# A change to a kernel

A Trainium2 kernel in raw Bass. Each change is traced through the code before it is run; then its result is given, and at the end why.

## The inputs

From the reference program:

~~~python
kernel_name = 'mk_adaln_d1_jaxref_r8_2eb056'
~~~

The reference program's inputs, by name, type and shape:

~~~text
L0_attn_x: float32 [2, 1024, 128]
L0_attn_W_dq: float32 [128, 32]
L0_attn_W_uq: float32 [32, 128]
L0_attn_W_dkv: float32 [128, 32]
L0_attn_W_uk: float32 [32, 128]
L0_attn_W_uv: float32 [32, 128]
L0_attn_W_o: float32 [128, 128]
L0_ffn_Wr1: float32 [128, 32]
L0_ffn_br1: float32 [32]
L0_ffn_Wr2: float32 [32, 8]
L0_ffn_br2: float32 [8]
L0_ffn_Ws1: float32 [128, 512]
L0_ffn_bs1: float32 [512]
L0_ffn_Ws2: float32 [512, 128]
L0_ffn_bs2: float32 [128]
L0_ffn_We1: float32 [8, 128, 512]
L0_ffn_be1: float32 [8, 512]
L0_ffn_We2: float32 [8, 512, 128]
L0_ffn_be2: float32 [8, 128]
L0_c: float32 [2, 128]
L0_wmod: float32 [128, 768]
~~~

## The kernel

This version passes the check below. Parts that the changes do not touch are left out, as marked.

~~~python
from contextlib import ExitStack
import concourse.bass as bass
from concourse import mybir
ALU = mybir.AluOpType
ACT = mybir.ActivationFunctionType
AX_X = mybir.AxisListType.X
F32 = mybir.dt.float32
BF16 = mybir.dt.bfloat16
U32 = mybir.dt.uint32
I32 = mybir.dt.int32
P = 128
LOWEST = -3.0e38
ONES2 = 1.0019378662109375
EPS = 1e-5
HQ = 4
DK = 8
VW = 32
CROSS = 72
HALF = 512
QW = HQ * HALF
NBUF = 5
def max_units():
    out = []
    for c in range(2):
        for i in range(4 * c, 4 * c + 4):
            w = P * (i - 4 * c + 1)
            n = HALF // w if w < 384 else 1
            if c:
                out += [(c, i, h, 1, 0, HALF, False, 0) for h in range(HQ)]
            out += [(c, i, h, n, HALF * c, w, True, c) for h in range(0, HQ, n)]
    return out
def score_units():
    out = []
    for c in range(2):
        for j in range(4 * c + 4):
            q0 = max(HALF * c, P * j)
            w = HALF * (c + 1) - q0
            n = HALF // w if w < 384 else 1
            out += [(c, j, h, n, q0, w, P * j == q0) for h in range(0, HQ, n)]
    return out
MAXU = max_units()
SCORE = score_units()
# ... lines 43 to 84 left out
def attention_order(tasks):
# ... lines 86 to 95 left out
    def next_max():
        turn_due()
        if maxes:
# ... lines 99 to 101 left out
            if k in LAST_MAX:
                turns.append([SPLIT, (t, LAST_MAX.index(k))])
    for _ in range(AHEAD):
        next_max()
    for g in range(tasks * NU):
# ... lines 107 to 111 left out
        while group < tasks * NG:
# ... lines 113 to 117 left out
            for k in range(group % NG, group % NG + pair):
                order.append(("weigh", group // NG, k))
                if k in LAST_GROUP:
                    outs.append((g + OUT + (group // NG == tasks - 1), (group // NG, LAST_GROUP.index(k))))
# ... lines 122 to 124 left out
    while group < tasks * NG:
        order.append(("weigh", group // NG, group % NG))
        if group % NG in LAST_GROUP:
            outs.append((0, (group // NG, LAST_GROUP.index(group % NG))))
        group += 1
    order += [("out", *x) for _, x in outs[:-1]]
    order += [("begin", 0, 0), ("half", 3, 0), ("half", 3, 1), ("first", 0, 0), UPS[0], UPS[1]]
    for i in range(ROUTED):
# ... lines 133 to 135 left out
        if i in LISTS:
            order += [("list", LISTS[i][0], part) for part in LISTS[i][1]]
# ... lines 138 to 145 left out
def unit_banks(units, turned_out):
    last_of, held, prior = {}, [], []
    last, chain, ring = False, 0, 0
    after = units.index(turned_out)
    lent = None
    for a, (kind, t, k) in enumerate(units):
        last = last or kind == "half"
# ... lines 153 to 155 left out
        elif (kind, t, k) in SPARE_BANK:
            b = 4
        elif a > after:
# ... lines 159 to 171 left out
def adaln_layer(nc, x, cT, wmod, wdqT, wdkvT, wuq, wuk, wuv, wo, wr1, br1, wr2, br2,
                ws1, ws2, bs2, we1, we2, be2, b1T, out):
    B, S, C = x.shape
    assert (B, S, C) == (2, 1024, 128)
    NT = B * S // P
    NE = we1.shape[0]
    FF = ws1.shape[1]
    NF = FF // P
    NQ = 16 // HQ
    T = B * NQ
    ORDER = attention_order(T)
    AUX = [x for x in ORDER if x[0] not in NOT_IN_RING
           and (x[0] != "down" or x[2] == 3)]
    HELD, PRIOR, LAST_TURN, LOAN = unit_banks(AUX, ("turn", T - 1, 1))
    WIDE = next(NU * t + k for kind, t, k in ORDER[ORDER.index(("turn", T - 1, 1)):] if kind == "score")
    PLACE = {x: a for a, x in enumerate(AUX)}
    BY_ACT = [x for x in AUX if x in ON_ACT]
    BY_DVE = [x for x in AUX if x not in ON_ACT]
    LENT, BACK, task = {}, {}, None
    for kind, t, k in ORDER:
        if kind == "out" and k == 0:
            task = t
        elif (kind, t, k) in SPARE_BANK:
            LENT[kind, t, k] = task
            BACK[task + 1] = (kind, t, k)
# ... lines 197 to 203 stand in the diff
    SPARE = ROUTED - SLOTS * 2 // P
    ROWW = C + 1
    XR = 16
    ROWS = 16
    ROUND = 1.5 * 2 ** 23
    FREE = 8
    with ExitStack() as ctx:
        def sb(name, shape, dt):
            return ctx.enter_context(nc.sbuf_tensor(name, shape, dt))
        def sem(name):
            return ctx.enter_context(nc.semaphore(name))
        sc = ctx.enter_context(nc.psum_tensor("sc", [P, RING, 512], F32))
        mx = ctx.enter_context(nc.psum_tensor("mx", [P, RING, 512], F32))
        oacc = ctx.enter_context(nc.psum_tensor("oacc", [P, 2, 512], F32))
        aux = mx[:, 1:3, :]
        bank = [sc[:, 0, :], sc[:, 1, :], sc[:, 2, :], mx[:, 0, :]]
        unit = [(mx[:, 0, :], mx[:, 1, :], mx[:, 2, :], sc[:, 2, :], oacc[:, 0, :])[b] for b in HELD]
        x_sb = sb("x_sb", [P, NT, C], F32)
        cT_sb = sb("cT_sb", [P, B], F32)
        cs = sb("cs", [P, B], F32)
        csB = sb("csB", [P, B, P], F32)
        wmod_sb = sb("wmod_sb", [P, 6 * C], F32)
# ... lines 226 to 233 left out
        bg = sb("bg", [P, B, C], F32)
        b1_sb = sb("b1_sb", [P, (NE + 1) * NF], F32)
        ident = sb("ident", [P, P], F32)
        identb = sb("identb", [P, P], BF16)
        after = sb("after", [P, HQ, P], BF16)
        later = sb("later", [P, HALF], F32)
        masked = sb("masked", [P, 2, HALF], F32)
        iota8 = sb("iota8", [P, NE], F32)
        wqkv = sb("wqkv", [P, 3, C], F32)
        modT = sb("modT", [P, 6, B], F32)
        scl = sb("scl", [P, 2, B], F32)
        gB = sb("gB", [P, 2, B, C], F32)
        wog = sb("wog", [P, B, C], F32)
# ... lines 247 to 256 left out
        parts = sb("parts", [P, 2, 3, NT * P], BF16)
        valt = sb("valt", [P, NT, C], F32)
        S3 = sb("S3", [P, 3, 2, HQ * S], BF16)
        vb = sb("vb", [P, 2, 8, HQ, VW], F32)
        pr = sb("pr", [P, NBUF, HQ, HALF], F32)
        mxp = sb("mxp", [P, 2, 2, HQ, 4], F32)
        negm = sb("negm", [P, 2, HQ * 4], F32)
        negr = sb("negr", [P, 2, HQ * 4], F32)
        neg3 = sb("neg3", [P, 2, 3, HQ * 4], BF16)
        negT = sb("negT", [3 * HQ * 4, 2, P], BF16)
        osb = sb("osb", [P, 2, 512], F32)
        r1 = osb
        rden = sb("rden", [P, 2, 4, HQ], F32)
        attn = sb("attn", [P, NT, C], F32)
        xn = attn
        raw = [attn[:, 4 * k:4 * k + 4, :].rearrange("p n c -> p (n c)") for k in (2, 3)] + [
            hT[:, HALF * k:HALF * k + HALF] for k in range(2)]
        gsgn, gabs = (raw[k].rearrange("p (k b c) -> p k b c", k=2, b=B) for k in range(2))
        ones3 = pr[0:3, NBUF - 1, 0, 0:HALF // 2].bitcast(BF16)
        aT = [hT[:, 1024:1536], hT[:, 1536:2048], hT[:, 1536:2048], osb[:, 0, :]]
        sT = [[pr[:, c, f, :] for f in range(NF)] for c in range(4)]
        weights = S3[:, 0:2, :, :].rearrange("p s a n -> p (s a n)").bitcast(F32).rearrange("p (e n) -> p e n", e=NE)
        free = parts[:, :, :, :].rearrange("p a b n -> p (a b n)")
        yk = free[:, 0:4 * NT * C].bitcast(F32).rearrange("p (n k c) -> p n k c", k=2, c=C)
        late = S3[:, 2, :, :].rearrange("p a n -> p (a n)").bitcast(F32)
# ... lines 282 to 294 left out
        rowm = free[:, 6400:6400 + 4 * B * C].bitcast(F32).rearrange("p (k b c) -> p k b c", k=2, b=B)
# ... lines 296 to 308 left out
        place = sb("place", [P, 4, NE], F32)
        place1 = sb("place1", [P, 2, 4, NE], F32)
        rowi = sb("rowi", [P, 4, 2, 4], I32)
        at_e = sb("at_e", [P, NE + 1], F32)
        upto = sb("upto", [P, NE, NE], F32)
        numt = sb("numt", [P, max(TILES)], F32)
        full_e = sb("full_e", [P, NE], F32)
        more_e = sb("more_e", [P, NE], F32)
        below = sb("below", [P, NE, NE], F32)
        ends_e = sb("ends_e", [P, NE], F32)
        gap_e = sb("gap_e", [P, NE], F32)
        took_e = sb("took_e", [P, NE], F32)
        past = sb("past", [P, max(TILES), NE], F32)
        pastw = sb("pastw", [P, max(TILES), NE], F32)
        tile_e = sb("tile_e", [P, max(TILES)], F32)
        tile_q = sb("tile_q", [P, max(TILES)], F32)
        tile_i = sb("tile_i", [P, ROUTED], I32)
        tile_r = sb("tile_r", [P, ROUTED], I32)
        rowz = sb("rowz", [P, NE], I32)
        idle = sb("idle", [P, 256], F32)
        bcur = sb("bcur", [P, FREE, NF], F32)
        turned = sb("turned", [P, 2], F32)
# ... lines 331 to 341 stand in the diff
            shift_ready yk_in0 yk_in1 yk_in2 yk_in3 bg_ready chosen_ready rowmod_ready h2_ready
            xt_ready xt_done up_w down_w hid_ready y_done
            const_ready pad_ready chain_v chain_p chain_a cs_ready csb_ready comp_ready wqkv_ready mod_ready mod_done r1b_ready ones_ready
            var_ready std_ready xn_ready xT_ready hT_ready qk_ready hi_ready r1_ready mid_ready lo_ready lo1_ready
            v_ready v_done aux_ready aux_free negm_ready neg3_ready score_ready exp_done
            vb_ready pv_done o_done var2_ready
            xn2_ready gx_ready up_ready dn_ready acc_done y_ready wog_ready
            act_free rowm_ready gs_ready""".split()
        s = {n: sem(n) for n in names}
        x_in = [s[f"x_in{k}"] for k in range(4)]
        parts_out = [s["parts_out0"], s["parts_out1"]]
        s_in = [s[f"s_in{k}"] for k in range(3)]
        rows_in = [s[f"rows_in{k}"] for k in range(XR)]
        sent = [s[f"sent{k}"] for k in range(4)]
        y_stored = [s[f"y_stored{k}"] for k in range(ROWS)]
# ... lines 357 to 363 stand in the diff
            return (s["act_free"] if x in ON_ACT else s["aux_free"], FREED[x])
        def score_bank(g):
            return bank[(WIDE + (g - WIDE) % 4) % 3 if (g - WIDE) % 4 < 3 else 3] if g >= WIDE else bank[g % RING]
        def place_of(t):
# ... lines 368 to 377 stand in the diff
            def load_x(g):
                sp.dma_start(x_sb[:, 4 * g:4 * g + 4, :], xv[:, 4 * g:4 * g + 4, :]).then_inc(x_in[g], 16)
            load_x(0)
            for dst, src in ((wd_sb[:, 0, :], wdqT), (wd_sb[:, 1, :], wdkvT), (wu_sb[:, 0, :], wuq),
                             (wu_sb[:, 1, :], wuk), (wu_sb[:, 2, :], wuv)):
                sp.dma_start(dst, src).then_inc(s["wq_in"], 16)
            for g in range(1, 4):
                load_x(g)
            sp.dma_start(wo_sb[:, :], wo).then_inc(s["wo_in"], 16)
            sp.wait_ge(s["ones_ready"], 1)
            for r3 in range(3):
                sp.dma_start(S3[CROSS:CROSS + 3, r3, 0, :].rearrange("r (m n) -> r m n", n=HALF),
                             ones3.unsqueeze(1).broadcast_to([3, HQ * S // HALF, HALF])).then_inc(s["ones_out"], 16)
            def store_first(half):
                cols = slice(HALF * half, HALF * half + HALF)
# ... lines 393 to 433 stand in the diff
                sp.wait_ge(*freed(("turn", t, c)))
                sp.dma_start(S3[CROSS:CROSS + 3, r3, 1, QW * c:QW * c + QW].rearrange("r (s q) -> r s q", q=P),
                             negT[:, c, :]).then_inc(s["negrow"], 16)
# ... lines 437 to 448 stand in the diff
            for dst, src in ((wr1_sb[:, :], wr1), (br1_sb[:, :], br1), (wr2_sb[0:32, :], wr2),
                             (wr2_sb[32:33, :], br2),
                             (be2_sb[:, :, :], be2.unsqueeze(0).broadcast_to([P, NE, C])),
                             (bs2_sb[:, :], bs2.broadcast_to([P, C])),
                             (b1_sb[:, :], b1T), (sh_up[:, :], ws1),
                             (sh_dn[:, :, :], ws2.rearrange("(f p) c -> p f c", p=P))):
                sp.dma_start(dst, src).then_inc(s["w2_in"], 16)
            for t in range(1, T):
# ... lines 457 to 464 stand in the diff
            sp.dma_start(weights[:, :, 0:FF], we1.rearrange("e c f -> c e f")).then_inc(s["ew_in"], 16)
            for f in range(NF):
                sp.dma_start(weights[:, :, FF + C * f:FF + C * f + C],
                             we2.rearrange("e (f p) c -> f p e c", p=P)[f]).then_inc(s["ew_in"], 16)
            def load_rows(i):
                phase = max(p for p in range(3) if FIRST_TILE[p] <= i)
                if i == FIRST_TILE[phase]:
                    sp.wait_ge(s["list_ready"], phase + 1)
                    for g in range((0, 2, 3)[phase], phase + 2):
                        sp.wait_ge(sent[g], 16 * 8)
                    if phase == 2:
                        sp.wait_ge(s["filled"], 16 * (NE + 1))
                if i >= XR:
                    sp.wait_ge(y_stored[(i - XR) % ROWS], 16 * ((i - XR) // ROWS + 1))
                at = sp.value_load(tile_r[0:1, i:i + 1], min_val=0, max_val=P * (NE * REGION + SPARE - 1))
                sp.dma_start(xrow[:, i % XR, :], xd[bass.ds(at, P), :]).then_inc(rows_in[i % XR], 16)
            sp.wait_ge(s["blank_ready"], 1)
            sp.dma_start(xd[NE * REGION * P:, :].rearrange("(d p) c -> p d c", p=P),
                         junk[:, NE:, :]).then_inc(s["filled"], 16)
            for i in range(FIRST_TILE[2]):
                load_rows(i)
            sp.wait_ge(s["rowz_ready"], 1)
            for e in range(NE):
                at = sp.value_load(rowz[0:1, e:e + 1], min_val=0, max_val=P * (NE * REGION - 1))
                sp.dma_start(xd[bass.ds(at, P), :], junk[:, e, :]).then_inc(s["filled"], 16)
            for i in range(FIRST_TILE[2], ROUTED):
                load_rows(i)
            for j in range(ROWS):
                sp.wait_ge(y_stored[j], 16 * len(range(j, ROUTED, ROWS)))
            for g in range(4):
                sp.dma_start(yk[:, 4 * g:4 * g + 4, :, :],
# ... lines 496 to 498 left out
            for g in range(4):
                sp.wait_ge(s["y_ready"], g + 1)
                sp.dma_start(yv[:, 4 * g:4 * g + 4, :], yout[:, 4 * g:4 * g + 4, :]).then_inc(s["y_out"], 16)
            sp.wait_ge(s["y_out"], 64)
        @block.gpsimd
        def _(pool):
# ... lines 505 to 512 left out
            pool.tensor_copy(identb[:, :], ident[:, :]).then_inc(s["const_ready"], 1)
            chained(pool.memset(after[:, :, :], 0.0))
            pool.affine_select(out=after[:, :, :], in_=after[:, :, :], compare_op=ALU.is_ge, fill=LOWEST,
                               base=0, pattern=[[0, HQ], [1, P]], channel_multiplier=-1).then_inc(s["const_ready"], 1)
            chained(pool.memset(later[:, :], 0.0))
            pool.affine_select(out=later[:, HALF - P:HALF], in_=later[:, HALF - P:HALF], compare_op=ALU.is_ge,
# ... lines 519 to 525 left out
            def low(n, r):
                b, kq, half = QK[n]
                cols = slice(b * S + 512 * half, b * S + 512 * half + 512)
                pool.wait_ge(s["mid_ready"], n + 1)
                pool.tensor_tensor(parts[:, kq, 2, cols], r, parts[:, kq, 1, cols],
                                   ALU.subtract).then_inc(s["lo_ready"], 1)
                pool.wait_ge(*low_done(n))
            def residue(n):
                b, kq, half = QK[n]
                cols = slice(b * S + 512 * half, b * S + 512 * half + 512)
                pool.wait_ge(*freed(("proj", n, 0)))
                pool.wait_ge(s["hi_ready"], n + 1)
                pool.tensor_tensor(raw[n % 4], raw[n % 4], parts[:, kq, 0, cols],
# ... lines 539 to 542 left out
            chained(pool.memset(vb[:, :, :, :, DK:DK + 1], 1.0))
# ... lines 544 to 568 left out
            def values(t):
# ... lines 570 to 576 left out
                src = valt[:, 8 * b:8 * b + 8, HQ * DK * u:HQ * DK * u + HQ * DK]
                pool.tensor_copy(vb[:, t % 2, :, :, 0:DK],
                                 src.rearrange("p j (h d) -> p j h d", h=HQ)).then_inc(s["vb_ready"], 1)
            def second_rstd(g):
                ns = slice(4 * g, 4 * g + 4)
# ... lines 582 to 584 left out
            def refine(g):
                ns = slice(4 * g, 4 * g + 4)
# ... lines 587 to 593 left out
            def scaled_rows(g):
# ... lines 595 to 599 left out
                chained(pool.tensor_tensor(own[:, :, 0, 0:C], xn[:, 4 * g:4 * g + 4, :],
                                           rowm[:, 1, g // 2:g // 2 + 1, :].broadcast_to([P, 4, C]), ALU.mult))
                pool.iota(rowski[:, g % 2, :, :, C], pattern=[[2, 4], [1, 2]], base=8 * g, channel_multiplier=2 * NT)
            def second_rows(g):
                own = rowsk[:, g % 2, :, :, :]
                chained(pool.tensor_tensor(own[:, :, 1, 0:C], own[:, :, 0, 0:C],
                                           rowm[:, 0, g // 2:g // 2 + 1, :].broadcast_to([P, 4, C]), ALU.add))
            def first_rows(g):
                own = rowsk[:, g % 2, :, :, :]
                pool.tensor_tensor(own[:, :, 0, 0:C], own[:, :, 0, 0:C],
                                   rowm[:, 0, g // 2:g // 2 + 1, :].broadcast_to([P, 4, C]), ALU.add).then_inc(s["h2_ready"], 1)
# ... lines 611 to 614 left out
            def add_bias(g):
                b = g // 2
                tiles = slice(4 * g, 4 * g + 4)
                pool.tensor_tensor(x_sb[:, tiles, :], x_sb[:, tiles, :],
                                   bg[:, b:b + 1, :].broadcast_to([P, 4, C]), ALU.add).then_inc(s["x3_ready"], 1)
# ... lines 620 to 633 left out
            for kind, t, k in ORDER:
                if kind == "max" and k == 0 and t < 2:
                    values(t)
                elif kind == "max" and k in LAST_MAX:
                    split_max(t, LAST_MAX.index(k))
# ... lines 639 to 696 left out
        def _(act):
            act.dma_start(cT_sb[:, :], cT).then_inc(s["c_in"], 16)
            act.dma_start(wmod_sb[:, 0:2 * C], wmod[:, 0:2 * C]).then_inc(s["wm_in0"], 16)
            act.dma_start(wmod_sb[:, 2 * C:], wmod[:, 2 * C:]).then_inc(s["wm_in1"], 16)
            act.wait_ge(s["c_in"], 16)
# ... lines 702 to 713 left out
            def hi(n):
                b, kq, half = QK[n]
# ... lines 716 to 719 left out
                act.activation(parts[:, kq, 0, b * S + 512 * half:b * S + 512 * half + 512],
                               qk_bank[n % 3] if n < 4 else raw[n % 4], ACT.Copy).then_inc(s["hi_ready"], 1)
            def mid(n):
                b, kq, half = QK[n]
                if n < 4:
                    act.wait_ge(s["r1_ready"], n + 1)
                else:
                    act.wait_ge(s["r1b_ready"], n - 3)
                act.activation(parts[:, kq, 1, b * S + 512 * half:b * S + 512 * half + 512], r1[:, n % 2, :] if n < 4 else raw[n % 4],
                               ACT.Copy).then_inc(s["mid_ready"], 1)
            def v_out(g):
                act.wait_ge(s["v_ready"], g + 1)
                act.activation(
                    valt[:, 4 * g:4 * g + 4, :], bank[g].rearrange("p (n c) -> p n c", n=4),
                    ACT.Copy).then_inc(s["v_done"], 1)
            root(0)
            h_out(0)
            root(1)
            hi(0)
            hi(1)
            mid(0)
            mid(1)
            h_out(1)
# ... lines 743 to 748 stand in the diff
            v_out(1)
            def normalise(n):
                act.activation(xn[:, n, :], x_sb[:, n, :], ACT.Identity, bias=shift[:, n:n + 1], scale=rst[:, n:n + 1]
                               ).then_inc(s["xn_ready"], 1)
            act.wait_ge(s["shift_ready"], 1)
            for n in range(8, 16):
                normalise(n)
            h_out(2)
            h_out(3)
            def exps(t, k):
                c, j, h, n, q0, w, _ = SCORE[k]
                g = NU * t + k
                group = NG * t + GROUPS.index((c, j))
                if h == 0 and group >= NBUF:
                    act.wait_ge(s["pv_done"], group - NBUF + 1)
                act.wait_ge(s["score_ready"], g + 1)
                src = score_bank(g)[:, 0:n * w].rearrange("p (h n) -> p h n", h=n)
                at = q0 - HALF * c
                act.activation(pr[:, group % NBUF, h:h + n, at:at + w], src, ACT.Exp,
                               scale=float(DK) ** -0.5).then_inc(s["exp_done"], 1)
            def o_out(t, c):
                act.wait_ge(s["pv_done"], NG * t + LAST_GROUP[c] + 1)
                if t >= 1:
                    act.wait_ge(s["aux_ready"], PLACE["out", t - 1, c] + 1)
                for cols in ([slice(0, 256), slice(256, 512)] if (t, c) == (T - 1, 1) else [slice(0, 512)]):
                    act.activation(osb[:, c, cols], oacc[:, c, cols], ACT.Copy).then_inc(s["o_done"], 1)
# ... lines 775 to 803 left out
            def x_copy(i):
                act.wait_ge(s["xt_ready"], i + 1)
                act.activation(xTg[:, i % 2, :], mx[:, 1, 0:P], ACT.Copy).then_inc(s["xt_done"], 1)
# ... lines 807 to 816 left out
            for kind, t, k in ORDER:
# ... lines 818 to 833 left out
                elif kind == "weigh" and k in LAST_GROUP:
                    weighed.append((at + 1, (t, LAST_GROUP.index(k))))
# ... lines 836 to 847 left out
                elif kind == "begin":
                    o_out(*weighed.pop(0)[1])
                    x_copy(0)
                    act.wait_ge(s["w2_in"], 16 * 9)
# ... lines 852 to 872 left out
        def _(dve):
# ... lines 874 to 888 left out
            def aggregate(ns, done, behind=0):
# ... lines 890 to 896 left out
                dve.tensor_tensor(var[:, ns[0]:ns[-1] + 1], mv[:, ns[0]:ns[-1] + 1, 1], eps[:, ns[0]:ns[-1] + 1],
                                  ALU.add).then_inc(done, 1)
            def normalise(n, done):
                dve.tensor_scalar(xn[:, n, :], x_sb[:, n, :], mv[:, n, 0:1], rst[:, n:n + 1], ALU.subtract,
                                  ALU.mult).then_inc(done, 1)
            def residue(n):
                b, kq, half = QK[n]
# ... lines 904 to 906 left out
                dve.tensor_tensor(r1[:, n % 2, :], qk_bank[n % 3],
                                  parts[:, kq, 0, b * S + 512 * half:b * S + 512 * half + 512],
                                  ALU.subtract).then_inc(s["r1_ready"], 1)
            def low(n):
                b, kq, half = QK[n]
                cols = slice(b * S + 512 * half, b * S + 512 * half + 512)
                dve.wait_ge(s["r1_ready"], n + 1)
                dve.wait_ge(s["mid_ready"], n + 1)
                dve.tensor_tensor(parts[:, kq, 2, cols], r1[:, n % 2, :], parts[:, kq, 1, cols],
# ... lines 916 to 924 left out
            chained(dve.tensor_copy(modT[:, 0:2, :], aux[:, 1, 0:2 * B].rearrange("p (j b) -> p j b", b=B)))
# ... lines 926 to 948 left out
            def mod_out(a):
                dve.wait_ge(s["aux_ready"], a + 1)
                chained(dve.tensor_copy(modT[:, 2:6, :], unit[a][:, 0:4 * B].rearrange("p (j b) -> p j b", b=B)))
                dve.tensor_scalar(scl[:, 1, :], modT[:, 4, :], 1.0, None, ALU.add).then_inc(s["aux_free"], 1)
                for b in range(B):
                    ins = dve.tensor_copy(csB[:, b, :], cs[:, b:b + 1].broadcast_to([P, P]))
                ins.then_inc(s["csb_ready"], 1)
            def gates_out(a):
                dve.wait_ge(*low_done(7))
                dve.wait_ge(s["aux_ready"], a + 1)
                gps = unit[a].rearrange("p (k b c) -> p k b c", k=2, b=B)
                chained(dve.tensor_scalar(gsgn, gps, 0.0, 2.0, ALU.is_ge, ALU.mult))
                chained(dve.tensor_scalar(gsgn, gsgn, -1.0, None, ALU.add))
                chained(dve.tensor_tensor(gabs, gps, gsgn, ALU.mult))
                dve.scalar_tensor_tensor(out=gB[:, :, :, :], in0=gabs, scalar=0.25, in1=gsgn,
                                         op0=ALU.max, op1=ALU.mult).then_inc(s["aux_free"], 1)
                dve.wait_ge(*freed(("gates", 0, 0)))
                dve.wait_ge(s["wo_in"], 16)
                for b in range(B):
                    ins = dve.tensor_tensor(wog[:, b, :], wo_sb[:, :], gB[:, 0, b, :], ALU.mult)
                ins.then_inc(s["wog_ready"], 1)
                dve.wait_ge(s["w2_in"], 16 * 9)
# ... lines 971 to 977 stand in the diff
                dve.tensor_copy(rowm[:, 0], mod[:, 0])
                dve.tensor_scalar(rowm[:, 1], mod[:, 1], 1.0, None, ALU.add).then_inc(s["aux_free"], 1)
                dve.wait_ge(*freed(("rowmod", 0, 0)))
                dve.sem_inc(s["rowm_ready"], 1)
            def attn_turned(g, a):
                dve.wait_ge(s["aux_ready"], a + 1)
                dve.tensor_copy(aT[g], unit[a]).then_inc(s["aux_free"], 1)
            def second_x(g, h, a):
                n, w = span(g, h)
                dve.wait_ge(s["aux_ready"], a + 1)
                dve.tensor_tensor(x_sb[:, n:n + w, :], unit[a][:, 0:P * w].rearrange("p (n c) -> p n c", n=w),
                                  x_sb[:, n:n + w, :], ALU.add).then_inc(s["aux_free"], 1)
            def second_stats(g, part):
                if part == 0 or g == 3:
                    dve.wait_ge(*freed(("wo", g, part if g == 3 else 0)))
                for n in range(4 * g + 2 * part, 4 * g + 2 * part + 2):
                    ins = dve.bn_stats(stats[:, n, :], x_sb[:, n, :])
                chained(ins)
            def second_var(g):
                ns = slice(4 * g, 4 * g + 4)
                for n in range(4 * g, 4 * g + 4):
                    ins = dve.bn_aggr(mv[:, n, :], stats[:, n, :])
                chained(ins)
                dve.tensor_tensor(var[:, ns], mv[:, ns, 1], eps[:, ns], ALU.add).then_inc(s["var2_ready"], 1)
            def second_rstd(g, rounds=3):
                ns = slice(4 * g, 4 * g + 4)
# ... lines 1004 to 1038 left out
            def best_index(g, part):
                for n in range(4 * g + 2 * part, 4 * g + 2 * part + 2):
                    ins = dve.max_index(topi[:, n, :], top[:, n, :], lg[:, n, :])
                chained(ins)
            def max_unit(t, k, a):
                c, i, h, n, _, w, diagonal, place = MAXU[k]
                dve.wait_ge(s["aux_ready"], a + 1)
                if diagonal:
                    d = DIAGONAL.index((t, k))
                    if d >= 2:
                        dve.wait_ge(*freed(("max", *DIAGONAL[d - 2])))
                    for m in range(n):
                        ins = dve.tensor_tensor_reduce(
                            masked[:, d % 2, w * m:w * m + w], unit[a][:, w * m:w * m + w], later[:, HALF - w:HALF],
# ... lines 1053 to 1063 left out
            def neg_out(t, c, a):
                dve.wait_ge(s["aux_ready"], a + 1)
                if t >= 1:
                    dve.wait_ge(s["negrow"], 16 * (2 * t + c - 1))
                dve.tensor_copy(negT[:, c, :], unit[a][0:3 * HQ * 4, 0:64].bitcast(BF16)).then_inc(s["aux_free"], 1)
# ... lines 1069 to 1072 left out
            def part_out(t, c, i, w, a):
                _, b, u = place_of(t)
                dve.wait_ge(s["aux_ready"], a + 1)
                ps = unit[a][:, 0:P * w].rearrange("p (i h c) -> p i h c", i=w, h=HQ)
                chained(dve.reciprocal(rden[:, c, i:i + w, :], ps[:, :, :, DK]))
                dst = attn[:, 8 * b + 4 * c + i:8 * b + 4 * c + i + w, HQ * DK * u:HQ * DK * u + HQ * DK]
                dve.tensor_tensor(dst.rearrange("p i (h c) -> p i h c", h=HQ), ps[:, :, :, 0:DK],
                                  rden[:, c, i:i + w, :].unsqueeze(3).broadcast_to([P, w, HQ, DK]),
                                  ALU.mult).then_inc(s["aux_free"], 1)
            def choose(g):
                ns = slice(4 * g, 4 * g + 4)
                chained(dve.tensor_copy(topf[:, ns, :], topi[:, ns, 0:2]))
                chained(dve.tensor_tensor(sel[:, g], iota8[:, :].unsqueeze(1).unsqueeze(1).broadcast_to([P, 2, 4, NE]),
                                          topf[:, ns, :].rearrange("p n k -> p k n").unsqueeze(3).broadcast_to([P, 2, 4, NE]),
# ... lines 1087 to 1089 left out
            def slots_of(g, a):
# ... lines 1091 to 1094 left out
                chained(dve.tensor_tensor(place[:, :, :], pfx[:, 0:4, :], carry[:, :].unsqueeze(1).broadcast_to([P, 4, NE]),
                                          ALU.add))
                dve.tensor_tensor(carry[:, :], carry[:, :], pfx[:, 4, :], ALU.add).then_inc(s["aux_free"], 1)
                chained(dve.tensor_tensor(place1[:, :, :, :], place[:, :, :].unsqueeze(1).broadcast_to([P, 2, 4, NE]), sel[:, g],
# ... lines 1099 to 1106 left out
            def tile_list(p, part):
                n, at = TILES[p], FIRST_TILE[p]
                if part == 0:
                    half = (1 - P) / (2 * P) if p < 2 else (P - 1) / (2 * P)
                    chained(dve.tensor_scalar(full_e[:, :], carry[:, :], 1.0 / P, half, ALU.mult, ALU.add))
# ... lines 1112 to 1114 left out
                elif part == 1:
                    chained(dve.tensor_tensor(below[:, :, :], more_e[:, :].unsqueeze(1).broadcast_to([P, NE, NE]),
                                              upto[:, :, :], ALU.mult))
                    chained(dve.tensor_reduce(ends_e[:, :], below[:, :, :], AX_X, ALU.add))
                    chained(dve.tensor_tensor(past[:, 0:n, :], numt[:, 0:n].unsqueeze(2).broadcast_to([P, n, NE]),
                                              ends_e[:, :].unsqueeze(1).broadcast_to([P, n, NE]), ALU.is_ge))
                elif part == 2:
                    chained(dve.tensor_tensor(pastw[:, 0:n, :], past[:, 0:n, :],
                                              gap_e[:, :].unsqueeze(1).broadcast_to([P, n, NE]), ALU.mult))
# ... lines 1124 to 1136 left out
            def shared_out(c, a):
                gate = gB[:, 1, c // 2:c // 2 + 1, :].broadcast_to([P, 4, C])
                tiles = slice(4 * c, 4 * c + 4)
# ... lines 1140 to 1147 left out
            def up_copy(i):
                if i == 0:
                    dve.wait_ge(s["ew_in"], 16 * (NF + 1))
# ... lines 1151 to 1162 left out
            def y_out(i):
# ... lines 1164 to 1168 left out
            def gate_sums():
                chained(dve.tensor_tensor(gt[:, :, :], lg[:, :, :], top[:, :, 0:1].broadcast_to([P, NT, NE]), ALU.subtract))
# ... lines 1171 to 1175 left out
            for kind, t, k in ORDER:
# ... lines 1177 to 1179 left out
                if kind == "max":
                    max_unit(t, k, a)
                    if k in LAST_MAX:
                        maxima(t, LAST_MAX.index(k))
# ... lines 1184 to 1241 left out
                elif kind == "score" and t == T - 1 and k in FIRST_LIST:
                    tile_list(0, FIRST_LIST.index(k))
# ... lines 1244 to 1250 left out
                elif kind == "half":
# ... lines 1252 to 1268 left out
                elif kind == "tail":
                    y_out(t)
# ... lines 1271 to 1280 left out
            for g in range(4):
                tiles = slice(4 * g, 4 * g + 4)
                gate = gB[:, 1, g // 2:g // 2 + 1, :].broadcast_to([P, 4, C])
# ... lines 1284 to 1291 left out
        def _(pe):
            def warm(n):
                for _ in range(n):
                    pe.matmul(mx[:, 0, :], identb[:, :], after[:, :, :].rearrange("p h n -> p (h n)"), start=True,
# ... lines 1296 to 1299 left out
            pe.wait_ge(s["wm_in0"], 16)
# ... lines 1301 to 1304 left out
            pe.wait_ge(s["wq_in"], 80)
# ... lines 1306 to 1309 left out
            def x_turn(g):
                if g >= 2:
                    pe.wait_ge(s["v_done"], g - 1)
                for i in range(4):
                    n = 4 * g + i
                    pe.wait_ge(s["xn_ready"], n + 1)
                    ins = pe.transpose(bank[g % 2][:, P * i:P * i + P], xn[:, n, :], ident[:, :])
                ins.then_inc(s["xT_ready"], 1)
            def project_to(dst, n):
                b, kq, half = QK[n]
                return pe.matmul(dst, wqkv[:, 1 - kq, :], hT[:, b * S + 512 * half:b * S + 512 * half + 512],
                                 start=True, stop=True)
            def project(n):
                pe.wait_ge(s["hT_ready"], QK[n][2] + 1)
                if n >= 3:
                    pe.wait_ge(s["r1_ready"], n - 2)
                project_to(qk_bank[n % 3], n).then_inc(s["qk_ready"], 1)
            def values_to(dst, g):
                for i in range(4):
                    n = 4 * g + i
                    ins = pe.matmul(dst[:, P * i:P * i + P], hT[:, P * n:P * n + P], wqkv[:, 2, :],
                                    start=True, stop=True)
# ... lines 1332 to 1337 stand in the diff
            warm(3)
            x_turn(1)
            warm(3)
            project(2)
            project(3)
            for g in range(2):
                values_to(bank[g], g).then_inc(s["v_ready"], 1)
            def ring_free(a):
                if AUX[a] in LENT:
                    pe.wait_ge(s["o_done"], 2 * LENT[AUX[a]] + 1)
                if PRIOR[a]:
                    pe.wait_ge(*freed(PRIOR[a]))
            def project_late(n, a):
                pe.wait_ge(s["hT_ready"], QK[n][2] + 3)
                ring_free(a)
                project_to(unit[a], n).then_inc(s["aux_ready"], 1)
            def values_late(g, a):
                pe.wait_ge(s["hT_ready"], g + 1)
                ring_free(a)
                values_to(unit[a], g).then_inc(s["aux_ready"], 1)
            def mod_late(a):
                pe.wait_ge(s["wm_in1"], 16)
                ring_free(a)
                for j in range(2, 6):
                    ins = pe.matmul(unit[a][:, 2 * j - 4:2 * j - 2], wmod_sb[:, C * j:C * j + C], cs[:, :],
                                    start=True, stop=True)
                ins.then_inc(s["aux_ready"], 1)
            def gates_late(a):
                pe.wait_ge(s["csb_ready"], 1)
                ring_free(a)
                for k in range(2):
                    for b in range(B):
                        ins = pe.matmul(unit[a][:, P * (2 * k + b):P * (2 * k + b) + P], csB[:, b, :],
                                        wmod_sb[:, C * (3 * k + 2):C * (3 * k + 3)], start=True, stop=True)
                ins.then_inc(s["aux_ready"], 1)
            def max_scores(t, k, a):
                c, i, h0, n, k0, w, diagonal, _ = MAXU[k]
                r3, _, _ = place_of(t)
                ring_free(a)
                if k == 0:
# ... lines 1378 to 1388 stand in the diff
                ins.then_inc(s["aux_ready"], 1)
            def turn_max(t, c, a):
                pe.wait_ge(s["neg3_ready"], 2 * t + c + 1)
                ring_free(a)
                pe.transpose(unit[a][0:3 * HQ * 4, 0:64].bitcast(BF16),
                             neg3[:, c, :, :].rearrange("p a c -> p (a c)"), identb[:, :]).then_inc(s["aux_ready"], 1)
            def score_unit(t, k):
                c, j, h0, n, q0, w, diagonal = SCORE[k]
                r3, _, _ = place_of(t)
                g = NU * t + k
                if g == WIDE + RING:
                    pe.wait_ge(*freed(LOAN))
                elif g >= RING:
                    pe.wait_ge(s["exp_done"], g - (RING if g < WIDE + RING else RING + 1) + 1)
                if g == 0:
                    pe.wait_ge(s["ones_out"], 48)
                    pe.wait_ge(s["hT_ready"], 4)
                    pe.wait_ge(s["r1_ready"], 4)
                if k == FIRST_SCORE[c]:
# ... lines 1408 to 1414 stand in the diff
                                    skip_group_check=(m > 0))
                if diagonal:
                    ins = pe.matmul(dst[:, 0:n * w].rearrange("p (h n) -> p h n", h=n)[:, :, 0:P], identb[:, :],
                                    after[:, 0:n, :], start=False, stop=True, skip_group_check=True)
                ins.then_inc(s["score_ready"], 1)
            def weigh(t, k):
                c, j = GROUPS[k]
                at = max(HALF * c, P * j) - HALF * c
                group = NG * t + k
                pe.wait_ge(s["exp_done"], NU * t + LAST_SCORE[k] + 1)
                if k == 0:
                    pe.wait_ge(s["vb_ready"], t + 1)
                if j == 0 and t >= 1:
                    pe.wait_ge(s["o_done"], 2 * t + c - 1)
                if k == 0 and t in BACK:
                    pe.wait_ge(*freed(BACK[t]))
                for h in range(HQ):
                    ins = pe.matmul(oacc[VW * h:VW * h + VW, c, at:HALF], vb[:, t % 2, j, h, :],
                                    pr[:, group % NBUF, h, at:HALF], start=(j == 0), stop=(j == 4 * c + 3))
                ins.then_inc(s["pv_done"], 1)
            def turn_out(t, c, a):
                pe.wait_ge(s["o_done"], 2 * t + c + 1)
# ... lines 1437 to 1448 left out
            def rowmod(a):
                ring_free(a)
                for k in range(2):
                    for b in range(B):
# ... lines 1453 to 1455 left out
            def attn_turn(g, h, a):
                n, w = span(g, h)
                pe.wait_ge(*freed(("half", 3, h) if g == 3 else ("out", NQ * (g // 2) + NQ - 1, g % 2)))
# ... lines 1459 to 1480 left out
            def route(g, h, a):
                n, w = span(g, h)
                pe.wait_ge(s["w2_in"], 16 * 9)
# ... lines 1484 to 1525 left out
            def turn_rows(i):
# ... lines 1527 to 1531 left out
                pe.transpose(mx[:, 1, 0:P], xrow[:, i % XR, 0:C], ident[:, :]).then_inc(s["xt_ready"], 1)
# ... lines 1533 to 1552 left out
            def fill(dst, n):
                for _ in range(n):
                    pe.matmul(dst, identb[:, :], parts[:, 0, 0, 0:HALF], start=True, stop=True)
            pe.wait_ge(s["mod_done"], 1)
            pe.wait_ge(s["r1_ready"], 4)
            for kind, t, k in ORDER:
# ... lines 1559 to 1580 left out
                elif kind == "half":
# ... lines 1582 to 1612 left out
def kernel(**inputs):
# ... lines 1614 to 1621 left out
    by_dim = lambda v: v.reshape(v.shape[0], -1, HQ, DK).swapaxes(2, 3).reshape(v.shape)
# ... lines 1623 to 1631 left out
    for name, v in data.items():
        v = _np.ascontiguousarray(v)
        arrays[f"in_{name}"] = v
        args.append(nc.dram_tensor(f"in_{name}", v.shape, _mybir.dt.from_np(v.dtype), kind="ExternalInput").ap())
    out = nc.dram_tensor("out_y", a["attn_x"].shape, _mybir.dt.float32, kind="ExternalOutput").ap()
# ... lines 1637 to 1639 left out
~~~

## The check

Each version is built for the chip and then run in the instruction-level simulator with its race detector on. The run must end, and the outputs must be finite and agree with the reference within bounds. A version can fail by a data race, a semaphore race, a deadlock, NaN or inf, wrong values, a read of memory that it has not written, or a refusal by the build. The simulator fills memory that was never written with NaN and refuses most reads of bytes that still belong to an earlier tile.

## Change 1, to the kernel above

~~~diff
--- before.py
+++ after.py
@@ -197,7 +197,7 @@
     FREED = {x: n + 1 for units in (BY_ACT, BY_DVE) for n, x in enumerate(units)}
     DIAGONAL = [(t, k) for t in range(T) for k in range(NM) if MAXU[k][6]]
     RING = 3
-    NLOAD = 4
+    NLOAD = 9
     TOK = B * S
     SLOTS = S * B
     REGION = SLOTS // P + 1
@@ -331,11 +331,12 @@
         sh_up = sb("sh_up", [P, FF], F32)
         sh_dn = sb("sh_dn", [P, NF, C], F32)
         NH = HQ * NQ
-        kd = nc.dram_tensor("k_parts", [B, 2, NQ, 3, DK, HQ, HALF], BF16, kind="Internal").ap()
-        qd = nc.dram_tensor("q_parts", [B, 2, NQ, DK, 3, HQ, HALF], BF16, kind="Internal").ap()
+        kd = nc.dram_tensor("k_parts", [B, NQ, DK, 3, HQ, S], BF16, kind="Internal").ap()
+        qd = nc.dram_tensor("q_parts", [B, 2, 3, NQ, DK, HQ, HALF], BF16, kind="Internal").ap()
+        q0 = nc.dram_tensor("first_q_parts", [2, 3, DK, HQ, HALF], BF16, kind="Internal").ap()
         xd = nc.dram_tensor("slot_rows", [(NE * REGION + SPARE) * P, ROWW], F32, kind="Internal").ap()
         yd = nc.dram_tensor("token_results", [2 * TOK + (NE + SPARE) * P, C], F32, kind="Internal").ap()
-        names = """x_in0 x_in1 x_in2 x_in3 c_in wm_in0 wm_in1 wq_in wo_in w2_in k_out q_out parts_out0 parts_out1 ones_out first_in0 first_in1 s_in0 s_in1 s_in2 negrow y_out ew_in
+        names = """x_in0 x_in1 x_in2 x_in3 c_in wm_in0 wm_in1 wq_in wo_in w2_in k_out q_out0 q_out1 parts_out0 parts_out1 ones_out first_in0 first_in1 s_in0 s_in1 s_in2 negrow y_out ew_in
             rows_in0 rows_in1 rows_in2 rows_in3 rows_in4 rows_in5 rows_in6 rows_in7 rows_in8 rows_in9 rows_in10 rows_in11 rows_in12 rows_in13 rows_in14 rows_in15
             y_stored0 y_stored1 y_stored2 y_stored3 y_stored4 y_stored5 y_stored6 y_stored7 y_stored8 y_stored9 y_stored10 y_stored11 y_stored12 y_stored13 y_stored14 y_stored15 y0_ready
             blank_ready filled rowz_ready x3_ready sent0 sent1 sent2 sent3 rowi_ready list_ready tile_ready
@@ -357,7 +358,6 @@
         yk_in = [s[f"yk_in{k}"] for k in range(4)]
         block = ctx.enter_context(nc.Block())
         QK = [(b, kq, half) for b in range(B) for half in range(2) for kq in range(2)]
-        done = lambda b, kq, half: QK.index((b, kq, half)) + 1
         qk_bank = [bank[2], oacc[:, 0, :], oacc[:, 1, :]]
         STATS = [slice(0, 4), slice(4, 8), slice(8, 16)]
         def freed(x):
@@ -368,10 +368,13 @@
             return (t + 1) % 3, t // NQ, t % NQ
         def low_done(n):
             return (s["lo1_ready"], 1) if n == 1 else (s["lo_ready"], max(n, 1))
+        def load_first_q(queue, c):
+            queue.wait_ge(s[f"q_out{c}"], 48)
+            queue.dma_start(S3[0:CROSS, 1, 1, QW * c:QW * c + QW],
+                            q0[c].rearrange("a d h n -> (a d) (h n)").unsqueeze(1).broadcast_to([3 * DK, 3, QW])
+                            ).then_inc(s[f"first_in{c}"], 16)
         def part_done(part, n):
             return low_done(n) if part == 2 else ((s["hi_ready"], s["mid_ready"])[part], n + 1)
-        def key_columns(h, key):
-            return QW * (key // HALF) + HALF * h + key % HALF
         @block.sync
         def _(sp):
             xv = x.rearrange("b (n p) c -> p (b n) c", p=P)
@@ -393,41 +396,39 @@
                 for part in range(3):
                     for kq in range(2):
                         sp.wait_ge(*part_done(part, QK.index((0, kq, half))))
-                        dst = qd[0, half, 0, :, part] if kq else kd[0, half, 0, part]
-                        sp.dma_start(dst, parts[0:HQ * DK, kq, part, cols]).then_inc(s[("k_out", "q_out")[kq]], 16)
-            def store_keys(b):
+                        dst = q0[half, part] if kq else kd[0, 0, :, part, :, cols]
+                        sp.dma_start(dst, parts[0:HQ * DK, kq, part, cols]).then_inc(s[("k_out", f"q_out{half}")[kq]], 16)
+            def store_parts(b):
                 u0 = 0 if b else 1
                 for part in range(3):
                     sp.wait_ge(*part_done(part, QK.index((b, 0, 1))))
-                    for c in range(2):
-                        cols = slice(b * S + HALF * c, b * S + HALF * c + HALF)
-                        sp.dma_start(kd[b, c, u0:NQ, part].rearrange("u d h n -> u (d h) n"),
-                                     parts[DK * HQ * u0:P, 0, part, cols]).then_inc(parts_out[b], 16)
-            def store_queries(b):
-                u0 = 0 if b else 1
+                    sp.dma_start(kd[b, u0:NQ, :, part, :, :].rearrange("u d h n -> (u d) h n"),
+                                 parts[DK * HQ * u0:P, 0, part, b * S:(b + 1) * S]).then_inc(parts_out[b], 16)
                 for part in range(3):
                     sp.wait_ge(*part_done(part, QK.index((b, 1, 1))))
                     for c in range(2):
                         cols = slice(b * S + HALF * c, b * S + HALF * c + HALF)
-                        sp.dma_start(qd[b, c, u0:NQ, :, part].rearrange("u d h n -> (u d) h n"),
+                        sp.dma_start(qd[b, c, part, u0:NQ, :, :, :].rearrange("u d h n -> (u d h) n"),
                                      parts[DK * HQ * u0:P, 1, part, cols]).then_inc(parts_out[b], 16)
-            def load_k(t, c, sem):
+            def load_k(t, cols, sem):
                 r3, b, u = place_of(t)
-                src = kd[b, c, u].rearrange("p d h n -> (p d) (h n)")
-                sp.dma_start(S3[0:CROSS, r3, 0, QW * c:QW * c + QW],
-                             src.unsqueeze(1).broadcast_to([3 * DK, 3, QW])).then_inc(sem, 16)
+                src = kd[b, u, :, :, :, cols].rearrange("d a h n -> (d a) h n")
+                for a in range(3):
+                    sp.dma_start(S3[24 * a:24 * a + 24, r3, 0, :].rearrange("r (h n) -> r h n", h=HQ)[:, :, cols],
+                                 src).then_inc(sem, 16)
             def load_q(t, c, sem):
                 r3, b, u = place_of(t)
-                src = qd[b, c, u].rearrange("d a h n -> (d a) (h n)")
-                sp.dma_start(S3[0:CROSS, r3, 1, QW * c:QW * c + QW],
-                             src.unsqueeze(0).broadcast_to([3, 3 * DK, QW])).then_inc(sem, 16)
+                for a in range(3):
+                    src = qd[b, c, a, u].rearrange("d h n -> d (h n)")
+                    sp.dma_start(S3[24 * a:24 * a + 24, r3, 1, QW * c:QW * c + QW],
+                                 src.unsqueeze(1).broadcast_to([DK, 3, QW])).then_inc(sem, 16)
             def load(t):
                 r3, b, _ = place_of(t)
-                sp.wait_ge(parts_out[b], 16 * 12)
+                sp.wait_ge(parts_out[b], 16 * 9)
                 if t >= 3:
                     sp.wait_ge(s["score_ready"], NU * (t - 2))
+                load_k(t, slice(0, S), s_in[r3])
                 for c in range(2):
-                    load_k(t, c, s_in[r3])
                     load_q(t, c, s_in[r3])
             def neg_rows(t, c):
                 r3, _, _ = place_of(t)
@@ -437,12 +438,11 @@
             for c in range(2):
                 store_first(c)
                 sp.wait_ge(s["k_out"], 48 * c + 48)
-                load_k(0, c, s[f"first_in{c}"])
-                sp.wait_ge(s["q_out"], 48 * c + 48)
-                load_q(0, c, s[f"first_in{c}"])
-            store_keys(0)
+                load_k(0, slice(HALF * c, HALF * c + HALF), s[f"first_in{c}"])
+                if c:
+                    load_first_q(sp, c)
+            store_parts(0)
             neg_rows(0, 0)
-            store_queries(0)
             load(1)
             neg_rows(0, 1)
             load(2)
@@ -457,8 +457,7 @@
                 for c in range(2):
                     neg_rows(t, c)
                     if t == 2 and c == 0:
-                        store_keys(1)
-                        store_queries(1)
+                        store_parts(1)
                 if t + 2 < T:
                     load(t + 2)
             sp.wait_ge(s["score_ready"], NU * (T - 1))
@@ -743,6 +742,7 @@
             hi(2)
             root(2)
             hi(3)
+            load_first_q(act, 0)
             mid(2)
             mid(3)
             v_out(0)
@@ -971,7 +971,7 @@
                 dve.tensor_tensor(bg[:, :, :], gB[:, 1, :, :], bs2_sb[:, :].unsqueeze(1).broadcast_to([P, B, C]),
                                   ALU.mult).then_inc(s["bg_ready"], 1)
             def rowmod_out(a):
-                dve.wait_ge(parts_out[1], 16 * 12)
+                dve.wait_ge(parts_out[1], 16 * 9)
                 dve.wait_ge(s["bg_ready"], 1)
                 dve.wait_ge(s["aux_ready"], a + 1)
                 mod = unit[a].rearrange("p (k b c) -> p k b c", k=2, b=B)
@@ -1332,6 +1332,7 @@
                 return ins
             x_turn(0)
             warm(2)
+            pe.matmul(mx[:, 0, 0:2 * P], identb[:, :], after[:, 0:2, :].rearrange("p h n -> p (h n)"), start=True, stop=True)
             pe.wait_ge(s["wqkv_ready"], 1)
             project(0)
             project(1)
@@ -1378,11 +1379,11 @@
                     if t:
                         pe.wait_ge(s_in[r3], 16 * NLOAD * (t // 3 + (t % 3 > 0)))
                 if t == 0 and k in (0, LAST_MAX[0] + 1):
-                    pe.wait_ge(s[f"first_in{c}"], 16 * 2)
+                    pe.wait_ge(s[f"first_in{c}"], 16 * 4)
                 dst = unit[a]
                 for m in range(n):
                     q = QW * (i // 4) + HALF * (h0 + m) + P * (i % 4)
-                    kk = key_columns(h0 + m, k0)
+                    kk = S * (h0 + m) + k0
                     ins = pe.matmul(dst[:, w * m:w * m + w], S3[0:CROSS, r3, 1, q:q + P],
                                     S3[0:CROSS, r3, 0, kk:kk + w], start=(m == 0), stop=True,
                                     skip_group_check=(m > 0))
@@ -1408,7 +1409,7 @@
                     pe.wait_ge(s["negrow"], 16 * (2 * t + c + 1))
                 dst = score_bank(g)
                 for m in range(n):
-                    kk = key_columns(h0 + m, P * j)
+                    kk = S * (h0 + m) + P * j
                     q = QW * c + HALF * (h0 + m) + q0 - HALF * c
                     ins = pe.matmul(dst[:, w * m:w * m + w], S3[0:CROSS + 3, r3, 0, kk:kk + P],
                                     S3[0:CROSS + 3, r3, 1, q:q + w], start=(m == 0), stop=True,
~~~

### Trace

1. Inventory.
   - `NLOAD` goes from 4 to 9.
   - `kd` becomes `[B, NQ, DK, 3, HQ, S]`, `qd` becomes `[B, 2, 3, NQ, DK, HQ, HALF]`, and a new DRAM tensor `q0` is `[2, 3, DK, HQ, HALF]`.
   - Semaphore `q_out` splits into `q_out0` and `q_out1`.
   - `done` and `key_columns` are removed. `load_first_q(queue, c)` is added.
   - `store_first` has new targets. `store_keys` and `store_queries` merge into `store_parts`. `load_k` and `load_q` become three DMAs per call, and `parts_out` waits go from 12 to 9 DMAs.
   - The first-load sequence, the t == 2 store and `rowmod_out`'s wait change.
   - ACT gains `load_first_q(act, 0)` after `hi(3)`.
   - PE gains one matmul into `mx[:, 0, 0:2 * P]`.
   - `first_in` waits go from 2 to 4 DMAs, and key columns become `S * (h0 + m) + ...`.

2. Do rows of S3 still pair the same parts and dims? Before, K row = 24·part + 3·d + rep and Q row = 24·rep + 3·d + part. Now K's source is `"d a h n -> (d a) h n"`, copied at `24 * a`, so K row = 24·rep + 3·d + part. In `load_q`, `qd[b, c, a, u]` with `unsqueeze(1).broadcast_to([DK, 3, QW])` at `24 * a` gives Q row = 24·part + 3·d + rep. The roles swap, and all nine part pairs remain for each d. `q0[c]` as `(a d)` repeated by 3 gives (8a + d)·3 + rep = 24a + 3d + rep, which agrees with `load_q`.

3. Key columns. `load_k` writes `"r (h n) -> r h n"` with `[:, :, cols]`, so column = 1024·h + key. Readers use `S * (h0 + m) + k0` and `S * (h0 + m) + P * j`. For h = 3, j = 7 the slice is 3072 + 896 = 3968 to 4096, the end of the 4096-column row. An off-diagonal max unit has k0 = 0 and w = 512, one run inside head h. Q columns are unchanged, `QW * c + HALF * h`. The layouts match.

4. Stores and shapes. The partition order after `by_dim` is u·32 + d·4 + h. `kd[0, 0, :, part, :, cols]` is [8, 4, 512] against `parts[0:32, ...]` [32, 512], the same pairing of forms the old stores used. In `store_parts`, (u d) merges because u's stride is DK times d's. With u0 = 1 the destination is [24, 4, 1024] against [96, 1024], and with u0 = 0 it is [32, 4, 1024] against [128, 1024]. In `load_k`, (d a) merges with strides 3·HQ·S and HQ·S. SBUF destinations keep the partition as dim 0, and innermost runs are contiguous.

5. Is every DRAM byte written before its read? Task 0 reads `kd[0, 0]`, stored by both halves of `store_first`, and `q0`, stored likewise. Tasks 1 to 3 read u = 1..3 of b = 0, stored with u0 = 1. Tasks 4 to 7 read b = 1 with u0 = 0. No task after 0 reads `qd[0, :, :, 0]`, which is never stored.

6. Counts. `store_parts` issues 3 K DMAs and 3·2 Q DMAs, which is 9, matching `16 * 9` in `load` and `rowmod_out`. `load` issues 3 K and 2·3 Q, which is 9 = `NLOAD`. Task 1 has r3 = 2 and waits 144·1. Task 3 has r3 = 1 and waits 144·(1 + 0), correct because task 0 used `first_in`. Task 7 has r3 = 2 and waits 144·(2 + 1), after tasks 1, 4 and 7. `first_in{c}` gets 3 K + 1 Q = 64, matching `16 * 4`.

7. Could a semaphore wait be met by different increments? `k_out` reaches 48 from half 0's three stores, and half 1's are issued only after SP has passed that wait. The second wait is 96, the full total. `q_out0` and `q_out1` each receive exactly 48, from their own half. Had one `q_out` remained, ACT's wait could have mixed halves; the split closes that. `first_in0` is fed from two queues, but its only wait takes the full 64. The Trainium skill's DMA page says that only the full count means the data has landed, and each wait here is a full count.

8. Can ACT hang on `queue.wait_ge(s["q_out0"], 48)`? SP's `store_first(0)` needs hi, mid and lo of n = 0 and 1. ACT has already issued `hi(0)`, `hi(1)`, `mid(0)`, `mid(1)`. The lo steps need `mid_ready` of at most 2 and r1 of n = 0 and 1. `mid(2)`, which now follows the wait, feeds only later lo steps and later stores. Before `store_first(0)`, SP waits on `ones_ready`; `ones3` comes from `pr`. The DVE and Pool call sequences around low are left out. The printed `low` bodies need nothing issued after the new wait.

9. Removed waits: SP used to wait for `q_out` 48 and 96 before its later stores, and now SP itself waits only for `q_out1`. Could `rowm`, which aliases `parts` from flat element 6400 (Q part 0, columns from 256), be written while the half-0 Q store still reads? ACT's first-Q load is issued after `q_out0` 48. PE waits `first_in0` 64 before task 0's max units. DVE waits `aux_ready` from PE long before `rowmod_out`. That chain orders the store's read. `rowmod_out` also waits `parts_out[1]` at its full 144.

10. S3 reuse. `load(3)` overwrites slot 1 after `score_ready >= NU`, and PE issued those scores after `first_in0` and `first_in1`. The first-Q write covers rows 0 to 71 only, while the ones rows and `negT` rows sit at 72 to 74.

11. Strided overlap. Half 1's K load writes 1024·h + 512.. while PE may read 1024·h + 0..511 for task 0; no byte is shared. PE takes half 1 only after `first_in1` at `LAST_MAX[0] + 1`. `store_first(1)` likewise writes columns of `kd` disjoint from the half-0 read. The old Q stores also interleaved parts in DRAM without order among them.

12. Moved order: `store_parts(0)` now precedes `neg_rows(0, 0)`. Its waits on n = 2 and n = 3 were already met in `store_first(1)`, and `lo1_ready` was met in `store_first(0)`, so the move adds no dependency. At t == 2 the merged call stands where the pair stood.

13. New name `q0`: `score_units`, `max_scores`, `score_unit` and `exps` use `q0` or `k0` only as locals, so the closure in `load_first_q` and `store_first` reaches the DRAM tensor. Uses of `done`, `key_columns` or `q_out` in left-out lines cannot be seen, and every printed use is converted.

14. The added PE matmul takes `identb` and 256 bf16 columns of `after` into mx bank 0, right after `warm(2)`, which writes the same bank from the same operands. 256 fp32 values fit one bank, and `start=True` overwrites. `bank[0]` and `bank[1]`, holding `x_turn`'s output, are untouched.

15. Weighing: no fault follows from the printed lines. The riskiest new access is ACT's load of `q0[0]` into slot 1. It is closed by `queue.wait_ge(s[f"q_out{c}"], 48)` on its source side and by `pe.wait_ge(s[f"first_in{c}"], 16 * 4)` on its readers. What remains is the unseen DVE and Pool order near the new ACT wait. The forecast is that the version passes.

Verdict before the run: it passes the check (chance of passing: 84 in 100).

### Result

The version passed the check.

## Why change 1 passed

A near version failed with a semaphore race:

~~~text
SemaphoreRace: SP (I-85) increments semaphore 111:q_out from 48 to 64 and is not ordered after Activation (I-1618)'s wait for it >= 48, which can be met by SP (I-69) (incremented it to 16), SP (I-73) (incremented it to 32), SP (I-77) (incremented it to 48) and also by SP (I-73) (incremented it to 32), SP (I-77) (incremented it to 48) and this update: on hardware the wait may pass after either.
~~~

From that version to this one:

~~~diff
--- before.py
+++ after.py
@@ -337,5 +337,5 @@
         xd = nc.dram_tensor("slot_rows", [(NE * REGION + SPARE) * P, ROWW], F32, kind="Internal").ap()
         yd = nc.dram_tensor("token_results", [2 * TOK + (NE + SPARE) * P, C], F32, kind="Internal").ap()
-        names = """x_in0 x_in1 x_in2 x_in3 c_in wm_in0 wm_in1 wq_in wo_in w2_in k_out q_out parts_out0 parts_out1 ones_out first_in0 first_in1 s_in0 s_in1 s_in2 negrow y_out ew_in
+        names = """x_in0 x_in1 x_in2 x_in3 c_in wm_in0 wm_in1 wq_in wo_in w2_in k_out q_out0 q_out1 parts_out0 parts_out1 ones_out first_in0 first_in1 s_in0 s_in1 s_in2 negrow y_out ew_in
             rows_in0 rows_in1 rows_in2 rows_in3 rows_in4 rows_in5 rows_in6 rows_in7 rows_in8 rows_in9 rows_in10 rows_in11 rows_in12 rows_in13 rows_in14 rows_in15
             y_stored0 y_stored1 y_stored2 y_stored3 y_stored4 y_stored5 y_stored6 y_stored7 y_stored8 y_stored9 y_stored10 y_stored11 y_stored12 y_stored13 y_stored14 y_stored15 y0_ready
@@ -370,5 +370,5 @@
             return (s["lo1_ready"], 1) if n == 1 else (s["lo_ready"], max(n, 1))
         def load_first_q(queue, c):
-            queue.wait_ge(s["q_out"], 48 * c + 48)
+            queue.wait_ge(s[f"q_out{c}"], 48)
             queue.dma_start(S3[0:CROSS, 1, 1, QW * c:QW * c + QW],
                             q0[c].rearrange("a d h n -> (a d) (h n)").unsqueeze(1).broadcast_to([3 * DK, 3, QW])
@@ -398,5 +398,5 @@
                         sp.wait_ge(*part_done(part, QK.index((0, kq, half))))
                         dst = q0[half, part] if kq else kd[0, 0, :, part, :, cols]
-                        sp.dma_start(dst, parts[0:HQ * DK, kq, part, cols]).then_inc(s[("k_out", "q_out")[kq]], 16)
+                        sp.dma_start(dst, parts[0:HQ * DK, kq, part, cols]).then_inc(s[("k_out", f"q_out{half}")[kq]], 16)
             def store_parts(b):
                 u0 = 0 if b else 1
@@ -1333,4 +1333,5 @@
             x_turn(0)
             warm(2)
+            pe.matmul(mx[:, 0, 0:2 * P], identb[:, :], after[:, 0:2, :].rearrange("p h n -> p (h n)"), start=True, stop=True)
             pe.wait_ge(s["wqkv_ready"], 1)
             project(0)
~~~

The easiest place to break was the first query load's move to ACT. In the earlier kernel SP itself ran `sp.wait_ge(s["q_out"], 48 * c + 48)` before `store_first(1)`, so half 1's increments could not begin until half 0's three stores had finished. That SP wait is gone for half 0. Once SP is past its `k_out` wait of 48, half 1's first Q store needs only `hi_ready` of 4, and `hi(3)` comes before ACT's new wait, so the store can be in flight while ACT waits.

The near version kept one `q_out`. Its message says ACT's wait for 48 can be met by I-69, I-73 and I-77, or by I-73, I-77 and I-85, which takes the count from 48 to 64. I-85 is likely half 1's first Q store. ACT could then read `q0[0]` before one of its parts had landed.

In this version `f"q_out{half}"` and `queue.wait_ge(s[f"q_out{c}"], 48)` give each half its own semaphore, on which 3 × 16 = 48 is the whole total. The rule is in the message: an increment that a wait for DMAs still in flight did not count must be ordered after the wait or after the increments that it counted. The skill's DMA page agrees: stores sharing a semaphore in flight can fill each other's count.

The trace in hindsight. The forecast was right. Step 7 decided it: "Had one `q_out` remained, ACT's wait could have mixed halves; the split closes that" is the near version's message in advance. The recounts hold: 9 stores make 144, 9 loads make `NLOAD`, 64 on each `first_in`, and `rowm` starts at 6400 − 6144 = 256 in Q part 0. Step 8 left the DVE and Pool call order around `low` open, and step 13 left unseen uses of the removed names open. The pass settles both as far as the simulator goes; a chip run is not run.

To carry over. When a DMA wait moves to another queue, check whether the removed wait also kept later stores from incrementing the same semaphore; if those stores can now be in flight together with the ones that the wait counts, the wait is sound only where its count takes in every increment that is ordered neither after the wait nor after the increments that it counts.
